# A change to a kernel

A Trainium2 kernel in raw Bass. Each change is traced through the code before it is run; then its result is given, and at the end why.

## The inputs

From the reference program:

~~~python
kernel_name = 'mk_adaln_d2_jaxref_r8_d8c63c'
~~~

The reference program's inputs, by name, type and shape:

~~~text
L0_attn_x: float32 [16, 256, 128]
L0_attn_Wattn: float32 [128, 384]
L0_attn_battn: float32 [384]
L0_attn_Wproj: float32 [128, 128]
L0_attn_bproj: float32 [128]
L0_attn_embk: float32 [128, 8]
L0_attn_embv: float32 [128, 8]
L0_ffn_gate_w: float32 [128, 8]
L0_ffn_c_fc: float32 [8, 128, 512]
L0_ffn_fc_bias: float32 [8, 1, 512]
L0_ffn_c_proj: float32 [8, 512, 128]
L0_ffn_proj_bias: float32 [8, 1, 128]
L0_c: float32 [16, 128]
L0_wmod: float32 [128, 768]
L1_attn_wq: float32 [128, 128]
L1_attn_bq: float32 [128]
L1_attn_wk: float32 [128, 128]
L1_attn_bk: float32 [128]
L1_attn_wv: float32 [128, 128]
L1_attn_bv: float32 [128]
L1_attn_wo: float32 [128, 128]
L1_attn_bo: float32 [128]
L1_attn_wi1: float32 [64, 128]
L1_attn_bi1: float32 [64]
L1_attn_wi2: float32 [1, 64]
L1_attn_bi2: float32 [1]
L1_ffn_Wr: float32 [128, 8]
L1_ffn_br: float32 [8]
L1_ffn_Wi: float32 [8, 128, 512]
L1_ffn_bi: float32 [8, 512]
L1_ffn_Wg: float32 [8, 128, 512]
L1_ffn_bg: float32 [8, 512]
L1_ffn_Wo: float32 [8, 512, 128]
L1_ffn_bo: float32 [8, 128]
L1_ffn_gamma: float32 [8, 128]
L1_ffn_beta: float32 [8, 128]
L1_c: float32 [16, 128]
L1_wmod: float32 [128, 768]
~~~

## The kernel

This version passes the check below. Parts that the changes do not touch are left out, as marked.

~~~python
from contextlib import ExitStack
import concourse.bass as bass
from concourse import mybir
ALU = mybir.AluOpType
ACT = mybir.ActivationFunctionType
AX = mybir.AxisListType
F32 = mybir.dt.float32
I32 = mybir.dt.int32
U32 = mybir.dt.uint32
BF16 = mybir.dt.bfloat16
P = 128
B, T, C, H = 16, 256, 128, 16
HD = C // H
NTOK = B * T
NT = NTOK // P
CH = 512
NCH = NTOK // CH
# ... lines 18 to 25 left out
E = 8
def view(ap, offset, dims):
    return bass.AP(ap.tensor, ap.offset + offset, [list(ap.ap[0])] + dims)
def wait(eng, sem, value):
    if isinstance(value, int) and value <= 0:
        return
    eng.wait_ge(sem, value)
def phase_semaphore(nc, k, name):
# ... lines 34 to 48 left out
def norm_phase(nc, k, name, layer, beside, r, counted):
    with ExitStack() as ctx:
        def sb(n, s, dt=F32):
            return ctx.enter_context(nc.sbuf_tensor(n + name, s, dt))
        def sem(n):
            return phase_semaphore(nc, k, n + name)
# ... lines 55 to 63 left out
        block = ctx.enter_context(nc.Block())
# ... lines 65 to 76 left out
        def _(pe):
            def turn_back(c):
                wait_normed(pe, c)
                wait(pe, h_ready, c - 1)
                for j in range(4):
                    m = pe.transpose(ps_out[:, c % 2, j * P:(j + 1) * P], normed[:, c % 3, j * P:(j + 1) * P], k.ident[:, :])
                m.then_inc(back, 1)
            def rows(c):
                pe.wait_ge(h_ready, c + 1)
                if c == 0:
                    pe.wait_ge(ident_copied, 2)
                for u in (2 * c, 2 * c + 1):
                    wait(pe, r.rows_act if (u - 3) % 2 == 0 else r.rows_dve, (u - 3) // 2 + 1)
                    for t in (2 * u, 2 * u + 1):
                        m = pe.matmul(ps_rows[:, u % 3, t % 2 * (C + E):(t % 2 + 1) * (C + E)], k.hT[:, t * P:(t + 1) * P],
                                      ident_w[:, :], start=True, stop=True)
                    m.then_inc(rows_turned, 1)
            for n in range(NCH + 1):
                if chunk(n):
                    turn_back(n)
                if chunk(n - 1):
                    rows(n - 1)
# ... lines 99 to 193 left out
def spread(sp, a, b, paced=None):
# ... lines 195 to 211 left out
def open_phase(nc, d, k, a):
    with ExitStack() as ctx:
        def sb(n, s, dt=F32):
            return ctx.enter_context(nc.sbuf_tensor(n, s, dt))
        def sem(n):
            return phase_semaphore(nc, k, n)
# ... lines 218 to 239 left out
        x_in = [sem(f"x_in{i}") for i in range(NCH)]
# ... lines 241 to 253 left out
        a.q_out = [sem(f"q_out{n}") for n in range(NCH)]
        block = ctx.enter_context(nc.Block())
        EARLY = 4
        @block.sync
        def _(sp):
# ... lines 259 to 271 left out
            sp.dma_start(bv[:, :], bass.AP(d["L0_attn_battn"].tensor, 2 * C, [[0, P], [1, C]])).then_inc(w_in, 16)
# ... lines 273 to 278 left out
            sp.dma_start(a.ev_line[0:NREL, :], bass.AP(emb_v.tensor, (NREL - 1) * HD, [[0, NREL], [1, HD]])).then_inc(line_out, 16)
            sp.dma_start(a.ev_line[2 * NREL:3 * NREL, :], bass.AP(emb_v.tensor, 0, [[0, NREL], [1, HD]])).then_inc(line_out, 16)
# ... lines 281 to 284 left out
            for l, name in enumerate(("L0_attn_bproj", "L1_attn_bo")):
                sp.dma_start(proj_bias[:, l, :], bass.AP(d[name].tensor, 0, [[0, B], [1, C]])).then_inc(bias_in, 16)
# ... lines 287 to 298 left out
            sp.dma_start(a.ev[:, :], bass.AP(a.ev_line.tensor, 0, [[HD, P], [1, T * HD]])).then_inc(table_in, 16)
# ... lines 300 to 477 left out
        def _(dve):
# ... lines 479 to 542 left out
            for i in range(2, NCH + 3):
                if i < NCH:
# ... lines 545 to 555 left out
def rel_attention_phase(nc, k, a):
    with ExitStack() as ctx:
        def sb(n, s, dt=F32):
            return ctx.enter_context(nc.sbuf_tensor(n, s, dt))
        def sem(n):
            return phase_semaphore(nc, k, n)
# ... lines 562 to 570 left out
        gates, wproj = sb("gates0", [P, 2, 2, C]), sb("wproj_b0", [P, 2, C])
# ... lines 572 to 580 left out
        inv_copied, y_ready, projd, added = (sem(n) for n in ("inv_copied", "y_ready", "projd", "added"))
        wproj_ready, x_biased, stats_ready = (sem(n) for n in ("wproj_ready", "x_biased", "stats_ready_x"))
        gates_in = [sem(f"gates_in0{i}") for i in range(2)]
        summed, inv_ready, inv_spread, inv_turned = (sem(n) for n in ("summed", "inv_ready", "inv_spread", "inv_turned"))
        folded = sem("folded")
        block = ctx.enter_context(nc.Block())
        PAIRS = NP * B
        STEPS = PAIRS + NP + 1
        def exists(m):
            return 0 <= m < PAIRS
# ... lines 591 to 618 left out
        def _(sp):
            def gate_rows(b):
                wait(sp, wproj_ready, b - 1)
                wait(sp, x_biased, b - 1)
                sp.dma_start(gates[:, b % 2, :, :], bass.AP(k.gate_dram.tensor, 6 * C * b, [[0, P], [1, 2 * C]])).then_inc(gates_in[b % 2], 16)
            spread(sp, a, 1)
            sp.wait_ge(a.gates_out, 32)
            for b in range(2, B):
                if b % 2 == 0:
                    sp.wait_ge(a.q_out[b // 2], 16)
                sp.wait_ge(a.rel_ready, b - 1)
                gate_rows(b - 2)
                spread(sp, a, b, score)
            gate_rows(B - 2)
            gate_rows(B - 1)
        @block.gpsimd
        def _(pool):
# ... lines 636 to 648 left out
            def gate_weights(b):
                pool.wait_ge(gates_in[b % 2], 16 * (b // 2 + 1))
                wait(pool, projd, b - 1)
                pool.tensor_tensor(wproj[:, b % 2, :], a.wproj[:, :], gates[:, b % 2, 0, :], ALU.mult).then_inc(wproj_ready, 1)
                xs = k.x[:, 2 * b:2 * b + 2, :]
                pool.tensor_tensor(xs, xs, view(gates[:, b % 2, 1, :], 0, [[0, 2], [1, C]]), ALU.add).then_inc(x_biased, 1)
# ... lines 655 to 662 left out
            for m in range(STEPS):
# ... lines 664 to 672 left out
                elif j == 1:
                    if b + 1 < B:
                        rel(pool, a, b + 1)
                elif j == 2:
# ... lines 677 to 681 left out
        def _(pe):
# ... lines 683 to 759 left out
            def project(b):
                pe.wait_ge(y_ready, b + 1)
# ... lines 762 to 766 left out
            for m in range(STEPS):
# ... lines 768 to 780 left out
                elif j == 1:
# ... lines 782 to 787 left out
                elif j == 2:
# ... lines 789 to 809 left out
        def _(dve):
# ... lines 811 to 825 left out
            def normalize(b):
# ... lines 827 to 830 left out
                dve.tensor_tensor(y_T[:, b % 2, :], ps_y[:, 0, :], inv_y[:, :], ALU.mult).then_inc(y_ready, 1)
# ... lines 832 to 897 left out
def sparse_loads(sp, d, a):
# ... lines 899 to 906 left out
    sp.dma_start(a.bi2[:, :], bass.AP(d["L1_attn_bi2"].tensor, 0, [[0, P], [1, 1]]),
                 allow_slow_non_contiguous=True).then_inc(a.w_in, 16)
    for i, name in enumerate(("bk", "bv")):
        sp.dma_start(a.bkv[:, i * C:(i + 1) * C],
                     bass.AP(d["L1_attn_" + name].tensor, 0, [[0, P], [1, C]])).then_inc(a.w_in, 16)
    sp.wait_ge(a.w_in, 16 * 11)
TINY = 2.0 ** -126
def middle_phase(nc, k, r, a):
    with ExitStack() as ctx:
        def sb(n, s, dt=F32):
            return ctx.enter_context(nc.sbuf_tensor(n, s, dt))
        def sem(n):
            return phase_semaphore(nc, k, n)
# ... lines 920 to 922 left out
        before = sb("before", [P, 2, T])
        got, rows_in = r.got, r.rows_in
        both = sb("both", [P, 2, 4, C])
        stats = sb("stats1", [P, 4, 6])
        moments = k.moments
        std, rstd, shift = sb("std1", [P, NT]), sb("rstd1", [P, NT]), sb("shift1", [P, NT])
# ... lines 929 to 932 left out
        imp_col = sb("imp_col", [P, NT])
# ... lines 934 to 940 left out
        part_ready, both_ready, gated, added = sem("part_ready"), sem("both_ready"), sem("gated_m"), sem("added0")
        gates, gates_in = r.gates, r.gates_in
        stats_ready, var_ready, std_ready = sem("stats_ready_m"), sem("var_ready_m"), sem("std_ready_m")
        rstd_ready, shift_ready, norm_done = sem("rstd_ready_m"), sem("shift_ready_m"), sem("norm_done_m")
        back, h_ready, const_ready = sem("back_m"), sem("h_ready_m"), sem("const_ready_m")
        w_turned, w_copied, wi2_ready, pool_step = sem("w_turned1"), sem("w_copied1"), sem("wi2_ready"), sem("pool_step_m")
        q_ready, kv_ready, hid_ready, imp_ready = sem("q_ready1"), sem("kv_ready1"), sem("hid_ready1"), sem("imp_ready1")
        q_copied, kv_copied, hid_copied, imp_copied = sem("q_copied1"), sem("kv_copied1"), sem("hid_copied1"), sem("imp_copied1")
        col_turned, col_ready, ranked, bq_ready = sem("col_turned"), sem("col_ready"), sem("ranked"), sem("bq_ready")
        block = ctx.enter_context(nc.Block())
# ... lines 951 to 970 stand in the diff
            step(pool.memset(a.head_mask[:, :], 1.0))
            for p in range(4):
                m = a.head_mask[4 * HD * p:4 * HD * (p + 1), :]
                step(pool.affine_select(out=m, in_=m, compare_op=ALU.is_ge, fill=0.0, base=0,
                                        pattern=[[-HD, 4]], channel_multiplier=1))
                step(pool.affine_select(out=m, in_=m, compare_op=ALU.is_ge, fill=0.0, base=HD - 1,
# ... lines 977 to 984 stand in the diff
                pe.wait_ge(norm_done, n + 1)
                wait(pe, h_ready, n)
                for j in range(4):
                    m = pe.transpose(ps_out[:, j * P:(j + 1) * P], normed[:, n % 2, j * P:(j + 1) * P], k.ident[:, :])
# ... lines 989 to 1026 left out
                if chunk(i - 3):
                    keys_values(i - 3, 0)
                    importance(i - 3)
                if chunk(i - 3):
                    keys_values(i - 3, 1)
# ... lines 1032 to 1038 stand in the diff
                    act.activation(part[:, n % 2, j, :], got[:, 0, t, :], ACT.Copy, scale=r.weight[:, t:t + 1]).then_inc(part_ready, 1)
            def deviation(n):
                act.wait_ge(var_ready, n + 1)
                act.activation(std[:, 4 * n:4 * n + 4], moments[:, 4 * n:4 * n + 4, 1], ACT.Sqrt,
                               bias=k.eps[:, 0:1]).then_inc(std_ready, 1)
# ... lines 1044 to 1086 left out
                    importance(i - 3)
                if chunk(i - 1):
                    deviation(i - 1)
                    normalize(i - 1)
# ... lines 1091 to 1096 stand in the diff
                dve.wait_ge(added, n + 1)
                wait(dve, var_ready, n)
                dve.nop(nofuse=True)
                for j in range(4):
# ... lines 1101 to 1107 left out
            def weigh(n):
                wait(dve, added, n - 1)
                dve.wait_ge(part_ready, 4 * (n + 1))
                for j in range(4):
                    t = 4 * n + j
                    dve.scalar_tensor_tensor(out=both[:, n % 2, j, :], in0=got[:, 1, t, :], scalar=r.weight[:, NT + t:NT + t + 1],
                                             in1=part[:, n % 2, j, :], op0=ALU.mult, op1=ALU.add).then_inc(both_ready, 1)
# ... lines 1115 to 1126 left out
            def rank(n):
                dve.wait_ge(col_turned, n + 1)
                if n == 0:
                    dve.wait_ge(const_ready, 1)
# ... lines 1131 to 1171 left out
def sparse_attention_phase(nc, k, a):
    with ExitStack() as ctx:
        def sb(n, s, dt=F32):
            return ctx.enter_context(nc.sbuf_tensor(n, s, dt))
        def sem(n):
            return phase_semaphore(nc, k, n)
# ... lines 1178 to 1189 left out
        gates, wo = sb("gates1", [P, B, 2, C]), sb("wo_b1", [P, 2, C])
# ... lines 1191 to 1197 left out
        y_done, inv_copied, y_ready, projd = (sem(n) for n in ("y_done1", "inv_copied1", "y_ready1", "projd1"))
        added, biased = sem("added1"), sem("biased1")
        gates_in, wo_ready = sem("gates_in1"), sem("wo_ready1")
# ... lines 1201 to 1204 left out
        block = ctx.enter_context(nc.Block())
        k_at, v_at, out_at = 0, P, 2 * P
        ROUNDS = 2 * B
        def exists(m):
            return 0 <= m < ROUNDS
# ... lines 1210 to 1212 left out
        def _(sp):
            sp.dma_start(gates[:, :, :, :].rearrange("p b i c -> p b (i c)"),
                         bass.AP(k.gate_dram.tensor, 3 * C, [[0, P], [6 * C, B], [1, 2 * C]])).then_inc(gates_in, 16)
            sp.wait_ge(values_clear, 1)
            for b in range(B):
                sp.wait_ge(v_ready, b + 1)
                wait(sp, y_ready, b - 2)
                for h, r, n, c, at in pieces:
                    sp.dma_start(view(v_flat[at:at + n, b % 3, c, :, :], HD * h, [[4 * HD, 4], [1, HD]]),
                                 view(v_rows[r:r + n, b % 2, :], HD * h, [[4 * HD, 4], [1, HD]])).then_inc(v_in[b % 2], 16)
        @block.tensor
        def _(pe):
# ... lines 1225 to 1253 left out
            def values(b, parts):
                pe.wait_ge(copied, 2 * CHUNKS * (b + 1))
                pe.wait_ge(v_in[b % 2], 16 * len(pieces) * (b // 2 + 1))
                wait(pe, y_ready, b)
# ... lines 1258 to 1266 left out
            def project(b):
                pe.wait_ge(y_ready, b + 1)
# ... lines 1269 to 1294 left out
        def _(dve):
# ... lines 1296 to 1310 left out
            def normalize(b):
                dve.wait_ge(inv_copied, b + 1)
                dve.tensor_tensor(y_T[:, b % 2, :], ps_y[:, 0, :], inv_y[:, :], ALU.mult).then_inc(y_ready, 1)
# ... lines 1314 to 1369 left out
        def _(pool):
# ... lines 1371 to 1395 left out
            def gate_weights(b):
                wait(pool, projd, b - 1)
                if b == 0:
                    pool.wait_ge(gates_in, 16)
                pool.tensor_tensor(wo[:, b % 2, :], a.wo_T[:, :], gates[:, b, 0, :], ALU.mult).then_inc(wo_ready, 1)
                xs = k.x[:, 2 * b:2 * b + 2, :]
                pool.tensor_tensor(xs, xs, view(gates[:, b, 1, :], 0, [[0, 2], [1, C]]), ALU.add).then_inc(biased, 1)
# ... lines 1403 to 1420 left out
TOPK = 2
FF = 4 * C
FK = FF // P
CAPACITY = int(1.25 * NTOK * TOPK / E)
XS = 2 * P
MAXH = NTOK // P
SC = NTOK * TOPK // P + E - 1
PAIR_TILES = (SC - E) // 2
XTILES = PAIR_TILES + SC - 2 * PAIR_TILES
def halves(j):
    return 2 if j < PAIR_TILES else 1
def first_half(j):
    return 2 * min(j, PAIR_TILES) + max(j - PAIR_TILES, 0)
KT = TOPK * NT
def route_tables(nc, k, r, name, gate_w, gate_b, weights):
    r.w_in, r.const_ready, pool_step = (phase_semaphore(nc, k, n + name) for n in ("w_in", "const_ready", "pool_step"))
# ... lines 1437 to 1439 left out
    def beside(block):
        @block.sync
        def _(sp):
            sp.dma_start(r.w[:, :], gate_w).then_inc(r.w_in, 16)
            if gate_b is not None:
                sp.dma_start(r.bias[:, :], bass.AP(gate_b.tensor, 0, [[0, P], [1, E]])).then_inc(r.w_in, 16)
            for f, (_, b) in enumerate(weights.fc):
                for g in range(FK):
                    sp.dma_start(r.fc_biases[:, :, f, g], b[:, g * P:(g + 1) * P].rearrange("e p -> p e"),
                                 allow_slow_non_contiguous=True).then_inc(r.tables_in, 16)
            for i, t in enumerate(weights.rows):
                sp.dma_start(r.out_rows[:, i, :, :], bass.AP(t.tensor, 0, [[0, P], [1, E * C]])).then_inc(r.tables_in, 16)
            for n in range(NCH):
                sp.wait_ge(r.rows_act, n + 1)
                sp.wait_ge(r.rows_dve, n + 1)
                sp.dma_start(k.h_dram.rearrange("(n p) c -> p n c", p=P)[:, 4 * n:4 * n + 4, :],
                             r.rows[:, 4 * n:4 * n + 4, 0:C]).then_inc(r.h_stored, 16)
        @block.gpsimd
        def _(pool):
            step = Chain(pool, pool_step)
            def count(out, pattern, base=0, channel_multiplier=0):
                step(pool.iota(out, pattern, base=base, channel_multiplier=channel_multiplier,
                               allow_small_or_imprecise_dtypes=True))
            step(pool.memset(r.later[:, :], 0.0))
            step(pool.affine_select(out=r.later[:, :], in_=r.later[:, :], compare_op=ALU.is_gt, fill=-1.0, base=0,
                                    pattern=[[1, P]], channel_multiplier=-1))
            count(r.prio[:, :], [[-1, E]], base=E)
            count(r.steps[:, :, :], [[0, E], [P, MAXH]])
            count(r.lane[:, :], [[1, P]])
            count(r.column[:, :], [[1, SC]])
            count(r.choice_id[:, :], [[P, KT]], base=1, channel_multiplier=1)
            count(r.slot_id[:, :], [[P, SC]], base=TOPK * NTOK + 1, channel_multiplier=1)
            count(r.tile_no[:, 0:PAIR_TILES, :], [[2, PAIR_TILES], [0, E]])
            count(r.tile_no[:, PAIR_TILES:XTILES, :], [[1, XTILES - PAIR_TILES], [0, E]], base=2 * PAIR_TILES)
            pool.sem_inc(r.const_ready, 1)
    return beside
GROUP = 8
def route_phase(nc, k, r, name, biased, capacity, weights):
    with ExitStack() as ctx:
        def sb(n, s, dt=F32):
            return ctx.enter_context(nc.sbuf_tensor(n + name, s, dt))
        def sem(n):
            return phase_semaphore(nc, k, n + name)
        logit = r.rows[:, :, C:C + E]
        hit = sb("hit", [P, TOPK, NT, E])
        eq = sb("eq", [P, NT, E])
        top = sb("top", [P, TOPK, NT])
        best = sb("best", [P, NT])
        gap = sb("gap", [P, NT])
        upto = sb("upto", [P, KT, E])
        rank = sb("rank_e", [P, KT, E])
        ranked = sb("ranked_e", [P, KT, E])
        keep = sb("keep", [P, KT])
        need = sb("need", [P, E])
        pairs_i, odd_i = sb("pairs_i", [P, E], I32), sb("odd_i", [P, E], I32)
        pairs, odd = sb("pairs", [P, E]), sb("odd", [P, E])
        past, past_odd = sb("past", [P, E]), sb("past_odd", [P, E])
        bound, top_half = sb("bound", [P, E]), sb("top_half", [P, 1])
        start, last = sb("start", [P, E]), sb("last", [P, E])
        late = sb("late", [P, KT, E])
        past_all = sb("past_all", [P, XTILES])
# ... lines 1501 to 1507 stand in the diff
        column_hit = sb("column_hit", [P, 2 * GROUP, SC])
        owner_T = sb("owner_T", [SC, P])
        owner = sb("owner", [P, SC])
        token_f, second, free = sb("token_f", [P, SC]), sb("second", [P, SC]), sb("free", [P, SC])
# ... lines 1512 to 1519 left out
        block = ctx.enter_context(nc.Block())
        @block.sync
        def _(sp):
            if r.resident:
                for e in range(E):
                    for f, (w, _) in enumerate(weights.fc):
                        sp.dma_start(r.fc[:, e, f, :], w[e, :, :]).then_inc(r.weights_in, 16)
                    sp.dma_start(r.proj[:, e, :, :], weights.proj[e, :, :].rearrange("(f p) c -> p f c", p=P)).then_inc(r.weights_in, 16)
            sp.wait_ge(r.h_stored, 16 * NCH)
        @block.tensor
        def _(pe):
            pe.wait_ge(r.const_ready, 1)
            pe.wait_ge(hit_ready, 1)
            h = hit[:, :, :, :].rearrange("p c t e -> p (c t e)")
            pe.matmul(ps[:, 0, :], later[:, :], h, start=True, stop=False)
            pe.wait_ge(upto_ready, 1)
            pe.matmul(ps[:, 1, 0:E], k.ones[:, :], upto[:, KT - 1, :], start=True, stop=True).then_inc(total_ready, 1)
            pe.matmul(ps[:, 0, :], k.ones[:, :], upto[:, :, :].rearrange("p n e -> p (n e)"), start=False, stop=True).then_inc(rank_ready, 1)
            for n in range(KT):
                if n % GROUP == 0:
                    pe.wait_ge(lane_ready, n // GROUP + 1)
                pe.wait_ge(column_ready, n + 1)
                pe.matmul(ps[0:SC, 2, 0:P], column_hit[:, n % (2 * GROUP), :], lane_hit[:, n // GROUP % 2, n % GROUP, :],
                          start=n == 0, stop=n == KT - 1).then_inc(placed, 1)
            pe.wait_ge(owner_copied, 1)
            pe.transpose(ps[:, 0, 0:SC], owner_T[:, :], k.ident[0:SC, 0:SC]).then_inc(owner_turned, 1)
        @block.scalar
        def _(act):
            act.wait_ge(gap_ready, 1)
            act.activation(gap[:, :], gap[:, :], ACT.Exp).then_inc(exp_ready, 1)
            for n in range(KT):
                if n % GROUP == 0:
                    act.wait_ge(eq_ready, n // GROUP + 1)
                wait(act, placed, n - 2 * GROUP + 1)
                act.activation(column_hit[:, n % (2 * GROUP), :], column_eq[:, n // GROUP % 2, n % GROUP, :], ACT.Copy,
                               scale=choice_id[:, n:n + 1]).then_inc(column_ready, 1)
            act.wait_ge(placed, KT)
            act.activation(owner_T[:, :], ps[0:SC, 2, 0:P], ACT.Copy).then_inc(owner_copied, 1)
        @block.vector
        def _(dve):
            step = Chain(dve, dve_step)
            def over_e(v, n=NT):
                return view(v, 0, [[1, n], [0, E]])
            def for_all(v, n=NT):
                return view(v, 0, [[0, n], [1, E]])
            dve.wait_ge(r.rows_act, NCH)
            dve.wait_ge(r.const_ready, 1)
# ... lines 1567 to 1569 left out
            for c in range(TOPK):
# ... lines 1571 to 1581 left out
            for e in range(E):
                m = dve.tensor_tensor_scan(view(upto[:, :, :], e, [[E, KT]]), k.ones[:, 0:KT],
                                           view(hits, e, [[E, KT]]), 0.0, ALU.mult, ALU.add)
# ... lines 1585 to 1588 left out
            step(dve.reciprocal(r.weight[:, 0:NT], best[:, :]))
            step(dve.tensor_tensor(r.weight[:, NT:KT], r.weight[:, 0:NT], gap[:, :], ALU.mult))
# ... lines 1591 to 1611 left out
            step(dve.tensor_tensor(late[:, :, :], place, for_all(bound[:, :], KT), ALU.is_ge))
            step(dve.tensor_tensor(late[:, :, :], late[:, :, :], for_all(last[:, :], KT), ALU.mult))
            step(dve.tensor_tensor(rank[:, :, :], place, for_all(start[:, :], KT), ALU.add))
            step(dve.tensor_tensor(rank[:, :, :], rank[:, :, :], late[:, :, :], ALU.add))
            step(dve.tensor_tensor(ranked[:, :, :], rank[:, :, :], hits, ALU.mult))
            step(dve.tensor_reduce(slot[:, :], ranked[:, :, :], AX.X, ALU.add))
            step(dve.tensor_copy(slot_i[:, :], slot[:, :]))
            step(dve.tensor_scalar(part_i[:, 0, :], slot_i[:, :], P.bit_length() - 1, None, ALU.logical_shift_right))
            step(dve.tensor_scalar(part_i[:, 1, :], slot_i[:, :], P - 1, None, ALU.bitwise_and))
            step(dve.tensor_copy(part_f[:, :, :], part_i[:, :, :]))
            for g in range(KT // GROUP):
                wait(dve, column_ready, GROUP * (g - 1))
                dve.tensor_tensor(column_eq[:, g % 2, :, :], view(column[:, :], 0, [[0, GROUP], [1, SC]]),
                                  view(part_f[:, 0, :], GROUP * g, [[1, GROUP], [0, SC]]), ALU.is_equal).then_inc(eq_ready, 1)
# ... lines 1626 to 1629 left out
            reached = view(late[:, 0, :], 0, [[E, XTILES], [1, E]])
            step(dve.tensor_scalar(past_all[:, :], view(at, 0, [[E, XTILES]]), top_half[:, 0:1], -float(E), ALU.is_ge, ALU.mult))
            step(dve.tensor_tensor(reached, at, for_all(past[:, :], XTILES), ALU.is_ge))
            step(dve.tensor_tensor(at, at, for_all(past_odd[:, :], XTILES), ALU.is_ge))
# ... lines 1634 to 1641 left out
            step(dve.tensor_copy(owner[:, :], ps[:, 0, 0:SC]))
# ... lines 1643 to 1650 left out
UNROLL = 4
ROWS = 8
LEAD = 2
def choice_rows(sp, k, r, n):
    for c in range(TOPK):
        first = c * NT + 4 * n
        sp.dma_start(r.got[:, c, 4 * n:4 * n + 4, :],
                     k.y_dram.rearrange("(n p) c -> p n c", p=P)[:, first:first + 4, :]).then_inc(r.rows_in[n], 16)
def expert_phase(nc, k, r, name, weights, gated, ahead):
# ... lines 1660 to 1663 left out
    with ExitStack() as ctx:
        def sb(n, s, dt=F32):
            return ctx.enter_context(nc.sbuf_tensor(n + name, s, dt))
        def sem(n):
            return phase_semaphore(nc, k, n + name)
        fc = sb("fc", [P, UNROLL, nf, FF])
        proj = sb("proj", [P, UNROLL, FK, C])
        fc_bias = sb("fc_bias", [P, UNROLL, nf * FK])
# ... lines 1672 to 1675 left out
        act2 = sb("act2", [P, 2, FK, XS]) if gated else None
        y = sb("y", [P, UNROLL, 2, C])
# ... lines 1678 to 1680 left out
        if gated:
# ... lines 1682 to 1690 left out
        w_in = [sem(f"w_in{i}_") for i in range(UNROLL)]
        x_in = [sem(f"x_in{i}_") for i in range(ROWS)]
        x_turned, x_copied, fc_ready, act_ready = sem("x_turned"), sem("x_copied"), sem("fc_ready"), sem("act_ready")
        g_ready, out_ready, out_read, y_ready = sem("g_ready"), sem("out_ready"), sem("out_read"), sem("y_ready")
        stored = [sem(f"stored{i}_") for i in range(UNROLL)]
        block = ctx.enter_context(nc.Block())
        def exists(j):
# ... lines 1698 to 1703 stand in the diff
        def _(sp):
            if gated:
                sp.wait_ge(halved, 1)
            else:
                sp.wait_ge(tables_in, 16 * (nf * FK + nr))
            for j in range(0 if resident else XTILES):
                s = j % UNROLL
                wait(sp, out_ready, j - UNROLL + 1)
                e = sp.value_load(r.expert[0:1, j:j + 1], min_val=0, max_val=E - 1)
                for f, (w, _) in enumerate(weights.fc):
                    sp.dma_start(fc[:, s, f, :], w[bass.ds(e, 1), :, :].rearrange("o p f -> (o p) f")).then_inc(w_in[s], 16)
                sp.dma_start(proj[:, s, :, :], weights.proj[bass.ds(e, 1), :, :].rearrange("o (f p) c -> p (o f) c", p=P)).then_inc(w_in[s], 16)
                sp.dma_start(fc_bias[:, s, :], fc_biases[:, bass.ds(e, 1), :, :]).then_inc(w_in[s], 16)
# ... lines 1717 to 1725 stand in the diff
            def first_layer(n):
                slot, w = n % UNROLL, P * halves(n)
                if resident:
                    pe.wait_ge(w_copied, n + 1)
                else:
                    pe.wait_ge(w_in[slot], 16 * nw * count(n))
                pe.wait_ge(x_copied, n + 1)
                for g in range(2):
                    for l in range(nf):
                        wait(pe, act_ready, 2 * nf * (n - 1) + g * nf + l + 1)
                        for f in (2 * g, 2 * g + 1):
                            m = pe.matmul(ps_h[:, l, g, f % 2, 0:w], fc[:, slot, l, f * P:(f + 1) * P], x_T[:, slot % 2, 0:w],
                                          start=True, stop=True)
                        m.then_inc(fc_ready, 1)
            def turn(n):
                slot = n % ROWS
                pe.wait_ge(x_in[slot], 16 * moved(n, ROWS))
                wait(pe, x_copied, n)
                for h in range(halves(n)):
                    m = pe.transpose(ps_x[:, h * P:(h + 1) * P], x_rows[:, slot, h, :], k.ident[:, :])
                m.then_inc(x_turned, 1)
            def second_layer(j):
                s = j % UNROLL
                pe.wait_ge(g_ready if gated else act_ready, 2 * j + 2)
                wait(pe, out_read if gated else y_ready, j - 1)
                for h in range(halves(j)):
# ... lines 1752 to 1755 left out
            for j in range(-2, XTILES):
# ... lines 1757 to 1763 left out
        def _(act):
            def copy_weights(n):
                s = n % UNROLL
                wait(act, out_ready, n - UNROLL + 1)
                wait(act, act_ready, 2 * nf * (n - UNROLL + 1))
                e = act.value_load(r.expert[0:1, n:n + 1], min_val=0, max_val=E - 1)
                act.activation(fc[:, s, :, :].rearrange("p l f -> p (l f)"), r.fc[:, bass.ds(e, 1), :, :].rearrange("p o l f -> p (o l f)"), ACT.Copy)
                act.activation(fc_bias[:, s, :], fc_biases[:, bass.ds(e, 1), :, :].rearrange("p o l f -> p (o l f)"), ACT.Copy)
                act.activation(proj[:, s, :, :].rearrange("p f c -> p (f c)"), r.proj[:, bass.ds(e, 1), :, :].rearrange("p o f c -> p (o f c)"),
                               ACT.Copy).then_inc(w_copied, 1)
            if resident:
                act.wait_ge(r.weights_in, 16 * E * (nf + 1))
                act.wait_ge(tables_in, 16 * (nf * FK + nr))
                if gated:
# ... lines 1778 to 1780 left out
            for n in range(-1, XTILES + 1):
                if exists(n):
                    if resident:
                        act.wait_ge(w_copied, n + 1)
                    slot, w = n % UNROLL, P * halves(n)
                    for g in range(2):
                        for l in range(nf):
# ... lines 1788 to 1790 left out
                            for f in (2 * g, 2 * g + 1):
                                m = act.activation(out[:, slot % 2, f, 0:w], ps_h[:, l, g, f % 2, 0:w],
                                                   ACT.Tanh if l else ACT.Gelu, scale=0.5 if l else 1.0,
                                                   bias=fc_bias[:, slot, l * FK + f:l * FK + f + 1])
                            m.then_inc(act_ready, 1)
                n = n + 1
                if exists(n):
                    act.wait_ge(x_turned, n + 1)
                    wait(act, fc_ready, 2 * nf * (n - 1))
                    act.activation(x_T[:, n % 2, 0:P * halves(n)], ps_x[:, 0:P * halves(n)], ACT.Copy).then_inc(x_copied, 1)
# ... lines 1801 to 1803 left out
        def _(dve):
            dve.wait_ge(tables_in, 16 * (nf * FK + nr))
            if gated:
                dve.tensor_scalar(fc_biases[:, :, 1, :], fc_biases[:, :, 1, :], 0.5, None, ALU.mult).then_inc(halved, 1)
            def gate(n, g):
                slot, w = n % 2, P * halves(n)
                dve.wait_ge(act_ready, 4 * n + 2 * g + 2)
                a1 = act1[:, slot, 2 * g:2 * g + 2, 0:w]
                dve.scalar_tensor_tensor(out=a1, in0=act2[:, slot, 2 * g:2 * g + 2, 0:w], scalar=1.0, in1=a1,
                                         op0=ALU.add, op1=ALU.mult).then_inc(g_ready, 1)
            def rows(j):
                e = dve.value_load(r.expert[0:1, bass.ds(j, 1)], min_val=0, max_val=E - 1)
                return [view(out_rows[:, i, bass.ds(e, 1), :], 0, [[1, C]]) for i in range(nr)]
# ... lines 1817 to 1823 stand in the diff
                out_b, = rows(j)
                dve.wait_ge(out_ready, j + 1)
                y_free(j)
                dve.tensor_tensor(y[:, s, 0:halves(j), :], ps_o[:, s % 2, 0:P * halves(j)].rearrange("p (h c) -> p h c", c=C),
                                  each(out_b, j), ALU.add).then_inc(y_ready, 1)
            def residual(j, out_b):
                s = j % UNROLL
                n = halves(j)
# ... lines 1832 to 1847 left out
            def normalize(j, gamma, beta):
                s = j % UNROLL
                dve.wait_ge(inv_ready, j + 1)
                y_free(j)
                for h in range(halves(j)):
# ... lines 1853 to 1856 left out
                for h in range(halves(j)):
                    m = dve.scalar_tensor_tensor(out=y[:, s, h, :], in0=y[:, s, h, :], scalar=inv_std[:, s % 2, h:h + 1],
                                                 in1=beta, op0=ALU.mult, op1=ALU.add)
                m.then_inc(y_ready, 1)
            held = {}
            for j in range(-1, XTILES + 1):
                if gated:
                    if exists(j):
                        held[j] = rows(j)
                    if exists(j + 1):
                        gate(j + 1, 0)
                    if exists(j):
                        residual(j, held[j][0])
                    if exists(j + 1):
                        gate(j + 1, 1)
                    if exists(j - 1):
                        normalize(j - 1, held[j - 1][1], held[j - 1][2])
                elif exists(j):
                    finish(j)
        @block.gpsimd
        def _(pool):
            if gated:
                pool.memset(exponent[:, :], -0.5).then_inc(exponent_ready, 1)
                pool.wait_ge(exponent_ready, 1)
            def gather(j):
                slot = j % ROWS
                for h in range(halves(j)):
                    c = first_half(j) + h
                    pool.indirect_dma_start(out=x_rows[:, slot, h, :], out_offset=None, in_=k.h_dram,
                                            in_offset=bass.IndirectOffsetOnAxis(ap=r.token[:, c:c + 1], axis=0)).then_inc(x_in[slot], 16)
            def scatter(j):
                slot = j % UNROLL
                pool.wait_ge(y_ready, j + 1)
                pool.nop(nofuse=True)
                for h in range(halves(j)):
                    c = first_half(j) + h
                    pool.indirect_dma_start(out=k.y_dram, out_offset=bass.IndirectOffsetOnAxis(ap=r.dest[:, c:c + 1], axis=0),
                                            in_=y[:, slot, h, :], in_offset=None).then_inc(stored[slot], 16)
# ... lines 1895 to 1902 stand in the diff
                if exists(j + ROWS):
# ... lines 1904 to 1910 stand in the diff
                if gated and exists(j - 1):
                    scatter(j - 1)
def final_phase(nc, d, k, r):
    with ExitStack() as ctx:
        def sb(n, s, dt=F32):
            return ctx.enter_context(nc.sbuf_tensor(n, s, dt))
        def sem(n):
            return phase_semaphore(nc, k, n)
        got, rows_in = r.got, r.rows_in
        part = ctx.enter_context(nc.psum_tensor("ps_part_f", [P, 3, 4, C], F32))
        both = sb("both_f", [P, 3, 4, C])
        part_ready, both_ready, gated, added = sem("part_ready_f"), sem("both_ready_f"), sem("gated_f"), sem("added_f")
        gates, gates_in, stored = r.gates, r.gates_in, sem("stored_f")
        block = ctx.enter_context(nc.Block())
        def chunk(n):
            return 0 <= n < NCH
        @block.scalar
        def _(act):
            for n in range(NCH):
                act.wait_ge(rows_in[n], 16 * TOPK)
                wait(act, both_ready, 4 * (n - 2))
                for j in range(4):
                    t = 4 * n + j
                    act.activation(part[:, n % 3, j, :], got[:, 0, t, :], ACT.Copy, scale=r.weight[:, t:t + 1]).then_inc(part_ready, 1)
        @block.vector
        def _(dve):
            def weigh(n):
                wait(dve, added, n - 2)
                dve.wait_ge(part_ready, 4 * (n + 1))
                for j in range(4):
                    t = 4 * n + j
                    dve.scalar_tensor_tensor(out=both[:, n % 3, j, :], in0=got[:, 1, t, :], scalar=r.weight[:, NT + t:NT + t + 1],
                                             in1=part[:, n % 3, j, :], op0=ALU.mult, op1=ALU.add).then_inc(both_ready, 1)
            def add(n):
                dve.wait_ge(gated, n + 1)
                xs = k.x[:, 4 * n:4 * n + 4, :]
                dve.tensor_tensor(xs, xs, both[:, n % 3, :, :], ALU.add).then_inc(added, 1)
            for i in range(NCH + 1):
                if chunk(i):
                    weigh(i)
                if chunk(i - 1):
                    add(i - 1)
        @block.gpsimd
        def _(pool):
            pool.wait_ge(gates_in, 16)
            for n in range(NCH):
                pool.wait_ge(both_ready, 4 * (n + 1))
                y = view(both[:, n % 3, 0, :], 0, [[2 * C, 2], [C, 2], [1, C]])
                pool.tensor_tensor(y, y, view(gates[:, 2 * n, :], 0, [[C, 2], [0, 2], [1, C]]), ALU.mult).then_inc(gated, 1)
        @block.sync
        def _(sp):
            for n in range(LEAD, NCH):
                choice_rows(sp, k, r, n)
            out = d["out"].rearrange("(n p) c -> p n c", p=P)
            for n in range(NCH):
                sp.wait_ge(added, n + 1)
                sp.dma_start(out[:, 4 * n:4 * n + 4, :], k.x[:, 4 * n:4 * n + 4, :]).then_inc(stored, 16)
            sp.wait_ge(stored, 16 * NCH)
def experts(nc, d, k, name, layer, gate_w, gate_b, capacity, weights, gated, ahead, then):
    with ExitStack() as ctx:
        def sb(n, s, dt=F32):
            return ctx.enter_context(nc.sbuf_tensor(n + name, s, dt))
# ... lines 1973 to 1978 stand in the diff
        r.fc_biases, r.out_rows = sb("fc_biases", [P, E, len(weights.fc), FK]), sb("out_rows", [P, len(weights.rows), E, C])
        with ExitStack() as early:
            def tb(n, s):
                return early.enter_context(nc.sbuf_tensor(n + name, s, F32))
            k.hT = tb("hT", [P, NTOK])
            r.w, r.bias, r.prio, r.later = tb("gate_w", [P, E]), tb("gate_b", [P, E]), tb("prio", [P, E]), tb("earlier", [P, P])
            r.steps, r.tile_no = tb("steps", [P, E, MAXH]), tb("tile_no", [P, XTILES, E])
            r.lane, r.column = tb("lane", [P, P]), tb("column", [P, SC])
            r.choice_id = tb("choice_id", [P, KT])
            r.slot_id = tb("slot_id", [P, SC])
            r.rows = tb("h_rows", [P, NT, C + E])
            norm_phase(nc, k, "_n" + name, layer, route_tables(nc, k, r, name, gate_w, gate_b, weights), r, layer == 0)
            route_phase(nc, k, r, name, gate_b is not None, capacity, weights)
        r.got = sb("got", [P, TOPK, NT, C])
        r.gates, r.gates_in, r.gates_at = sb("gates", [P, B, C]), phase_semaphore(nc, k, "gates_in_" + name), (3 * layer + 2) * C
        r.rows_in = [phase_semaphore(nc, k, f"rows_in{n}_" + name) for n in range(NCH)]
        expert_phase(nc, k, r, "_x" + name, weights, gated, ahead)
# ... lines 1996 to 2002 left out
def layers_between(nc, d, k):
    with ExitStack() as ctx:
        def sb(n, s, dt=F32):
            return ctx.enter_context(nc.sbuf_tensor(n, s, dt))
        a = Place()
        a.qT, a.kv = sb("qT1", [P, NTOK]), sb("kv1", [P, NT, 2 * C])
        a.wo_T = sb("wo_T", [P, C])
        a.rank, a.places = sb("rank", [P, NT]), sb("places", [P, KEPT])
        a.head_mask = sb("head_mask1", [P, 4])
        with ExitStack() as early:
# ... lines 2013 to 2018 left out
            a.w_in = phase_semaphore(nc, k, "w_in1")
# ... lines 2020 to 2036 left out
def build(nc, d):
    with ExitStack() as ctx:
        def sb(n, s, dt=F32):
            return ctx.enter_context(nc.sbuf_tensor(n, s, dt))
        k = Place()
        k.semaphores = []
        k.ident, k.ones, k.eps = sb("ident", [P, P]), sb("ones", [P, P]), sb("eps", [P, 1])
        k.mod = sb("mod", [P, 2, 4, B])
        k.x = sb("x", [P, NT, C])
        k.moments = sb("moments_x", [P, NT, 2])
        k.gate_dram = nc.dram_tensor("gate_dram", (B, 2, 3, C), F32, kind="Internal").ap()
        k.h_dram = nc.dram_tensor("h_dram", (NTOK, C), F32, kind="Internal").ap()
        k.y_dram = nc.dram_tensor("y_dram", (TOPK * NTOK + SC * P, C), F32, kind="Internal").ap()
        layer0_attention(nc, d, k)
        layers_between(nc, d, k)
        layer1_experts(nc, d, k)
def layer0_attention(nc, d, k):
    with ExitStack() as ctx:
        def sb(n, s, dt=F32):
            return ctx.enter_context(nc.sbuf_tensor(n, s, dt))
        a = Place()
        a.ev_line = nc.dram_tensor("ev_line", (3 * NREL, HD), F32, kind="Internal").ap()
        a.q_dram = nc.dram_tensor("q_dram", (P, NTOK), F32, kind="Internal").ap()
        a.qT, a.kT, a.v = sb("qT0", [P, NTOK]), sb("kT0", [P, NTOK]), sb("v0", [P, NT * C])
# ... lines 2061 to 2065 left out
        a.row_no, a.row_part, a.row_t = sb("row_no", [P, 1], I32), sb("row_part", [P, 1], I32), sb("row_t", [P, 1])
# ... lines 2067 to 2090 left out
def kernel(**inputs):
# ... lines 2092 to 2096 left out
    for name in INPUTS:
        arrays[name] = np.ascontiguousarray(inputs[name])
        d[name] = nc.dram_tensor(name, arrays[name].shape, F32, kind="ExternalInput").ap()
    d["x"] = d["L0_attn_x"].rearrange("b t c -> (b t) c")
    out = nc.dram_tensor("out", (B, T, C), F32, kind="ExternalOutput").ap()
# ... lines 2102 to 2104 left out
~~~

## The check

Each version is built for the chip and then run in the instruction-level simulator with its race detector on. The run must end, and the outputs must be finite and agree with the reference within bounds. A version can fail by a data race, a semaphore race, a deadlock, NaN or inf, wrong values, a read of memory that it has not written, or a refusal by the build. The simulator fills memory that was never written with NaN and refuses most reads of bytes that still belong to an earlier tile. The race detector takes semaphore waits and drains, with what follows from them, as order. Queue order serves between TensorE's matmuls and transposes, except in the row-tile case below; on another engine it does not order a compute instruction's write after an earlier compute instruction's read, whatever the distance. It also counts as data races, when nothing orders them, two engines on one PSUM bank and 32-partition quadrant, reads included; two matmuls from different row tiles of one tiling mode into one bank and quadrant; and two Pool instructions in which different Q7 cores both read or both write the same 16 partitions, the cores being counted from each operand's start partition. A wait on an engine's compute instruction covers its earlier compute instructions. Most reads of SBUF or PSUM bytes last written under another tensor's name are refused, padding included.

## Change 1, to the kernel above

~~~diff
--- before.py
+++ after.py
@@ -951,20 +951,17 @@
         STEPS = NCH + 5
         def chunk(n):
             return 0 <= n < NCH
-        @block.sync
-        def _(sp):
-            for n in range(LEAD, NCH):
-                choice_rows(sp, k, r, n)
         @block.gpsimd
         def _(pool):
             step = Chain(pool, pool_step)
-            def gate(n):
-                pool.wait_ge(both_ready, 4 * (n + 1))
-                if n == 0:
-                    pool.wait_ge(gates_in, 16)
-                y = view(both[:, n % 2, 0, :], 0, [[2 * C, 2], [C, 2], [1, C]])
-                pool.tensor_tensor(y, y, view(gates[:, 2 * n, :], 0, [[C, 2], [0, 2], [1, C]]), ALU.mult).then_inc(gated, 1)
-            gate(0)
+            def choices(n):
+                for t in range(4 * n, 4 * n + 4):
+                    for c in range(TOPK):
+                        pool.indirect_dma_start(out=got[:, c, t, :], out_offset=None, in_=k.y_dram,
+                                                in_offset=bass.IndirectOffsetOnAxis(ap=r.slot[:, c * NT + t:c * NT + t + 1], axis=0)
+                                                ).then_inc(rows_in[n], 16)
+            choices(0)
+            choices(1)
             step(pool.memset(before[:, :, :], -TINY))
             step(pool.affine_select(out=before[:, :, :], in_=before[:, :, :], compare_op=ALU.is_gt, fill=0.0, base=0,
                                     pattern=[[P, 2], [-1, T]], channel_multiplier=1))
@@ -977,8 +974,8 @@
                                         pattern=[[HD, 4]], channel_multiplier=-1))
             pool.iota(a.places[:, :], [[1, KEPT]], base=0, channel_multiplier=0,
                       allow_small_or_imprecise_dtypes=True).then_inc(const_ready, 1)
-            for n in range(1, NCH):
-                gate(n)
+            for n in range(2, NCH):
+                choices(n)
         @block.tensor
         def _(pe):
             def to_columns(n):
@@ -1032,7 +1029,7 @@
         @block.scalar
         def _(act):
             def weigh(n):
-                act.wait_ge(rows_in[n], 16 * TOPK)
+                act.wait_ge(rows_in[n], 16 * TOPK * 4)
                 wait(act, both_ready, 4 * (n - 1))
                 for j in range(4):
                     t = 4 * n + j
@@ -1091,6 +1088,11 @@
         @block.vector
         def _(dve):
             def statistics(n):
+                dve.wait_ge(both_ready, 4 * (n + 1))
+                if n == 0:
+                    dve.wait_ge(gates_in, 16)
+                y = view(both[:, n % 2, 0, :], 0, [[2 * C, 2], [C, 2], [1, C]])
+                dve.tensor_tensor(y, y, view(gates[:, 2 * n, :], 0, [[C, 2], [0, 2], [1, C]]), ALU.mult).then_inc(gated, 1)
                 dve.wait_ge(gated, n + 1)
                 xs = k.x[:, 4 * n:4 * n + 4, :]
                 dve.tensor_tensor(xs, xs, both[:, n % 2, :, :], ALU.add).then_inc(added, 1)
@@ -1501,7 +1503,7 @@
         more = sb("more", [P, E, MAXH])
         slot = sb("slot_f", [P, KT])
         tile_e = sb("tile_e", [P, XTILES])
-        slot_i, part_i = sb("slot_i", [P, KT], I32), sb("part_i", [P, 2, KT], I32)
+        slot_i, part_i = r.slot, sb("part_i", [P, 2, KT], I32)
         part_f = sb("part_f", [P, 2, KT])
         lane_hit = sb("lane_hit", [P, 2, GROUP, P])
         column_eq = sb("column_eq", [P, 2, GROUP, SC])
@@ -1698,6 +1700,8 @@
             return 0 <= j < XTILES
         def count(j):
             return j // UNROLL + 1
+        def arrived(j):
+            return moved(j) if gated else count(j) if j >= 0 else 0
         def moved(j, ring=UNROLL):
             return sum(halves(i) for i in range(j % ring, j + 1, ring)) if j >= 0 else 0
         @block.sync
@@ -1717,9 +1721,14 @@
             if ahead:
                 ahead(sp)
             sp.dma_start(r.gates[:, :, :], bass.AP(k.gate_dram.tensor, r.gates_at, [[0, P], [6 * C, B], [1, C]])).then_inc(r.gates_in, 16)
+            for j in range(0 if gated else XTILES):
+                sp.wait_ge(y_ready, j + 1)
+                c, n = first_half(j), halves(j)
+                sp.dma_start(k.y_dram[c * P:(c + n) * P, :].rearrange("(h p) c -> p h c", p=P),
+                             y[:, j % UNROLL, 0:n, :]).then_inc(stored[j % UNROLL], 16)
             for i in range(UNROLL):
-                sp.wait_ge(stored[i], 16 * moved(XTILES - 1 - (XTILES - 1 - i) % UNROLL))
-            for n in range(LEAD):
+                sp.wait_ge(stored[i], 16 * arrived(XTILES - 1 - (XTILES - 1 - i) % UNROLL))
+            for n in range(LEAD if gated else 0):
                 choice_rows(sp, k, r, n)
         @block.tensor
         def _(pe):
@@ -1817,7 +1826,7 @@
             def each(row, j):
                 return view(row, 0, [[0, halves(j)], [1, C]])
             def y_free(j):
-                wait(dve, stored[j % UNROLL], 16 * moved(j - UNROLL))
+                wait(dve, stored[j % UNROLL], 16 * arrived(j - UNROLL))
                 dve.nop(nofuse=True)
             def finish(j):
                 s = j % UNROLL
@@ -1895,8 +1904,6 @@
             for j in range(ROWS):
                 gather(j)
             for j in range(XTILES + 1):
-                if not gated and exists(j - 1):
-                    scatter(j - 1)
                 if gated and exists(j):
                     pool.wait_ge(var_ready, j + 1)
                     pool.tensor_tensor(inv_std[:, j % 2, 0:halves(j)], moments[:, j % 2, 0:halves(j), 1], exponent[:, 0:halves(j)], ALU.pow).then_inc(inv_ready, 1)
@@ -1904,7 +1911,7 @@
                     if gated:
                         pool.wait_ge(out_read, j + 1)
                         pool.nop(nofuse=True)
-                    elif j == 0:
+                    else:
                         pool.wait_ge(x_turned, j + 1)
                         pool.nop(nofuse=True)
                     gather(j + ROWS)
@@ -1973,6 +1980,7 @@
         r = Place()
         r.weight, r.expert = sb("weight", [P, KT]), sb("expert", [P, XTILES], I32)
         r.token, r.dest = sb("token", [P, SC], I32), sb("dest", [P, SC], I32)
+        r.slot = sb("slot", [P, KT], I32)
         r.resident = True
         if r.resident:
             r.fc, r.proj = sb("fc_all", [P, E, len(weights.fc), FF]), sb("proj_all", [P, E, FK, C])
~~~

### Trace

1. The hunks, in order.
- Middle phase, SP: the `choice_rows` loop is removed. Pool: `gate` is removed; `choices(n)` gathers `got[:, c, t, :]` from `k.y_dram` by `r.slot`, onto `rows_in[n]`.
- Pool tail: `choices(2..7)` replaces `gate(1..7)`.
- ACT `weigh`: the `rows_in[n]` wait becomes 16·2·4.
- DVE `statistics`: takes over the gate multiply on `both`; touches `both_ready`, `gates_in`, `gated`.
- Route phase: `slot_i` becomes `r.slot`.
- Expert phase: new helper `arrived`.
- Expert SP: when not gated, direct stores of `y` to `y_dram` on `stored[j % 4]`; final waits use `arrived`; early `choice_rows` only when gated.
- `y_free` uses `arrived`.
- Pool: the ungated `scatter` is removed.
- Pool: the `x_turned` wait before `gather(j + ROWS)` now holds for every j.
- `experts`: allocates `r.slot`, [P, 64] I32.

2. Constants. NT = 32, NCH = 8, KT = 64, SC = 64 + 7 = 71, PAIR_TILES = 63 // 2 = 31, XTILES = 31 + 71 − 62 = 40. The middle phase is taken to follow the ungated layer, as the diff implies; the call at lines 1996 to 2036 is left out. The final phase and the gated path keep `moved`, `scatter` and `choice_rows`.

3. Do the stores stay in bounds and disjoint? j = 0 writes rows 0 to 255, j = 30 has c = 60 and writes halves 60 and 61, j = 31 has c = 62 and n = 1, j = 39 has c = 70 and ends at row 71·128 = 9088. `y_dram` has 8192 + 9088 rows. Each half is written once, and all rows below 9088 are written.

4. Does `stored` count right? One DMA per j adds 16. `y_free(4)` waits `stored[0] >= 16 * count(0)` = 16; `y_free(21)` waits `stored[1] >= 16 * count(17)` = 80, matching stores 1, 5, 9, 13, 17; `y_free(39)` waits `stored[3] >= 16 * count(35)` = 144, nine stores. For j < 4 `arrived` gives 0 and `wait` returns. The SP final wait: i = 0 gives j = 39 − 39 % 4 = 36, count 10, value 160; i = 3 gives j = 39, also 160. Ten stores per slot match.

5. Can two stores be in flight on one `stored` semaphore? The Trainium skill, DMA: Bandwidth & Descriptors, warns that a later DMA can fill an earlier one's count. Store j + 4 waits `y_ready >= j + 5`, raised by `finish(j + 4)`, which ran `y_free` on store j's full count. One store per slot is in flight. The same wait orders the overwrite of `y[:, s]` after the store's read, and `sp.wait_ge(y_ready, j + 1)` orders the read after the write.

6. Does SP block anything? `resident` is True, so the weight loop is empty. `ahead(sp)` and the gates DMA come first. The printed end of `sparse_loads` waits only on its own `a.w_in`. `finish(4)` needs store 0, which needs only `y_ready >= 1`. The chain has no cycle.

7. The waits lost with `scatter`. `scatter(j - 1)` waited `y_ready >= j`, which covered the reuse of `x_rows`. Now `gather(j + 8)` writes slot j % 8 after `x_turned >= j + 1`, raised by the last transpose of `turn(j)`, the reader of that slot; matmuls complete in program order. On `x_in[slot]`, `turn(j)` passed `16 * moved(j, ROWS)` before gather j + 8 issues, so the new increments follow that wait. j = 0 waits 1, j = 31 waits 32 for gather 39; `turn(j)` needs only gather j, issued earlier. Closed.

8. Is `r.slot` written before use, under its name? `step(dve.tensor_copy(slot_i[:, :], slot[:, :]))` writes all 64 columns into the tensor named `"slot" + name`, allocated in the outer context of `experts` beside `r.weight`, which the middle phase already reads. It lies outside `early`, so `got` cannot take its bytes. The name differs from `slot_f`. Growth is 256 bytes less the removed local tile. An I32 index is the form `r.token` has.

9. Does `slot` name the right row? `part_i` splits it into column `slot >> 7` and lane `slot & 127`. `owner_T[column, lane]` receives the choice id, and is transposed to `owner[lane, column]`. `gather` fills partition p of half c from `r.token[p, c]`. The store pattern `(h p) c -> p h c` puts that result at row (c + h)·128 + p, which is the slot. Choice index `c * NT + t` matches `r.weight[:, NT + t]` and the old `first = c * NT + 4 * n`. The mapping agrees.

10. What of choices dropped for capacity? If a dropped choice had no slot of its own, the gather would fetch another token's row. CAPACITY = 1280, `keep` exists, and lines 1591 to 1611 and the capacity passed for this layer are left out. The column one-hot is built from the same slot for all 64 choices with no printed mask, so distinct slots per choice are needed already for `owner`. The printed lines show no fault.

11. Are the gathers ordered after the stores? SP ends the expert block waiting on all four `stored` totals of 160; the gathers stand in the next block, on Pool. Before, the ordering for n < 2 was SP's own queue, for later n the same SP queue. Now it rests on the block boundary. The printed code needs that boundary to order engines: Pool reads `r.token`, written by DVE in the route phase, with no wait, and `sp.wait_ge(r.h_stored, 16 * NCH)` ends the route block to guard Pool's gathers from `h_dram` in the next. The new case has exactly that shape, and the SP final wait closes it.

12. `rows_in[n]`. Four tiles × two choices = 8 DMAs = 128 = 16·2·4. Only the total is waited for, and no early `choice_rows` adds to it when ungated. DVE reads `got[:, 1]` after `part_ready >= 4(n + 1)`, which follows ACT's wait. The destinations are disjoint. Repeated source rows are reads only.

13. The gate on DVE. It waits `both_ready >= 4(n + 1)`, raised by DVE's own `weigh(n)`. A hang would follow if `statistics(n)` preceded `weigh(n)`; the old code waited there on `gated`, which needed the same count, so `weigh(n)` comes first. The multiply is followed by `dve.wait_ge(gated, n + 1)` before the add, covering the same-engine read after write. `weigh(n + 2)` rewrites the slot after `added >= n + 1`. n = 0 waits 4 and `gates_in` 16; n = 7 waits 32 and reads gates rows 14 and 15 of 16. Both inputs start at partition 0, have three free dims and are fp32 in SBUF. If the left-out loop places `weigh(n + 1)` earlier, it writes the other slot.

14. Pool neighbours. `choices(0)`, `choices(1)` touch only `got`; the `step` chain touches `before` and `head_mask`. The removed `gate` waits guarded only `both` and `gates`, now on DVE. `const_ready` is raised before `choices(2)`, and Pool waits on nothing, so all 64 gathers issue freely.

15. Weighing. No printed line gives a race, a miscount or a hang. The riskiest new access is the indirect read of `y_dram` through `r.slot`, closed by `sp.wait_ge(stored[i], 16 * arrived(...))` at the block end and by the row mapping of step 9. The remaining doubt is the handling of dropped choices, in unprinted lines. The version is expected to pass.

Verdict before the run: it passes the check (chance of passing: 80 in 100).

### Result

The version failed with a data race.

~~~text
RaceCondition: Serialization hazard (Pool instruction with Q7 core 2 reading SBUF partitions 32-47 then Pool instruction with Q7 core 0 reading SBUF partitions 32-47): the earlier instruction completes at semaphore $134 >= 128 and engine Pool has only waited for $134 >= 0 when the current instruction issues; two Q7 cores both reading, or both writing, the same 16 SBUF partitions at the same time can corrupt data and hang the Pool engine (seen on trn2 hardware). Make the Pool engine wait for the earlier instruction's completion before it issues the current one.
Earlier instruction:
I-14471 :  PL DMACopy out=[dt.float32@got_m0_set+4480:[[8192, 128], [1, 128]]] in=[dt.float32@y_dram_set:[[128, 17280], [1, 128]], dt.int32@slot_m0_set+35:[[64, 128], [1, 1]], R[Pool_last_index_14469]] queue=qPoolDynamic mode=Copy oob_is_err=True cce_op=AluOpType.bypass single_packet=False ant_dge_precooked=False  update:S[rows_in0__m0]+=16
Current instruction:
I-14506 :  PL TensorScalarAffineSelect wait:S[pool_step_m]>=5 out=[dt.float32@head_mask1_set+128:[[4, 32], [1, 4]]] in=[R[Pool_zero], dt.float32@head_mask1_set+128:[[4, 32], [1, 4]]] base=0 pattern=[[-8, 4]] channel_multiplier=1 compare_op=AluOpType.is_ge fill_value=nan  update:S[pool_step_m]++1
~~~

## Trying a fix

The earlier instruction reads `slot_m0` at column 35 = 1 * 32 + 3, so it is the last gather of `choices(0)`: eight DMAs of 16 bring `rows_in0` to 128. The current one starts at `head_mask1` element 128 = 32 * 4, partition 32: the first `affine_select` for p = 1. Its wait for `pool_step_m` at 5 covers only the chain. The gather reads its indices in partitions 32-47 with Q7 core 2; the select, counted from its own start, reads them with core 0. The added early `choices(0)` set this off; `choices(1)` has the same slip, also against p = 2 and 3. A repair must keep gathers out of flight during those selects. Issuing every gather after the step chain does so without waiting for gathered data.

~~~diff
--- before.py
+++ after.py
@@ -961,6 +961,4 @@
                                                 in_offset=bass.IndirectOffsetOnAxis(ap=r.slot[:, c * NT + t:c * NT + t + 1], axis=0)
                                                 ).then_inc(rows_in[n], 16)
-            choices(0)
-            choices(1)
             step(pool.memset(before[:, :, :], -TINY))
             step(pool.affine_select(out=before[:, :, :], in_=before[:, :, :], compare_op=ALU.is_gt, fill=0.0, base=0,
@@ -975,5 +973,5 @@
             pool.iota(a.places[:, :], [[1, KEPT]], base=0, channel_multiplier=0,
                       allow_small_or_imprecise_dtypes=True).then_inc(const_ready, 1)
-            for n in range(2, NCH):
+            for n in range(NCH):
                 choices(n)
         @block.tensor
~~~

Every offset select now completes, through the `pool_step` chain, before the first gather. The `iota` between them starts at partition 0, as do the gathers' index reads, so the cores match. Counts on `rows_in[n]` stay at 128, and Pool's constants wait for nothing, so no cycle arises. `Chain` is unprinted; that it waits after each step is likely from the value 5. Dropped choices and other left-out lines remain a moderate risk of a hidden second fault. Chance of passing: 83 in 100.

The patched version passed the check.

The run confirms that with all gathers after the selects and the `iota` the hazard is gone and no second fault shows; the patched version was not run on a chip. The patch cures the fault: the selects are complete before an index is read. That rests on left-out `Chain` lines, which the forecast calls likely. It gives up the overlap of the first 16 gathers with the constants; gathers on Pool and direct stores stay.

## Why change 1 failed

The rule comes from the check's statement and the message: two unordered Pool instructions race when different Q7 cores both read, or both write, the same 16 partitions, with the cores counted from each operand's start partition, even in different tensors.

In the passing kernel `gate(0)` stood where the first gathers were put. It is a Pool engine instruction, so the later waits on the step semaphore covered it before the selects. A DMA's completion is not covered by such a wait on a later compute instruction.

The message reports corruption and hangs on trn2.

The trace in hindsight. Step 14 went wrong: "`choices(0)`, `choices(1)` touch only `got`; the `step` chain touches `before` and `head_mask`." It left out the index operand `ap=r.slot[...]`, assumed that different tensors cannot conflict, and never applied the check's rule on Q7 cores, which goes by partitions. Step 15's "No printed line gives a race" falls with it: the riskiest new access was the SBUF read of `r.slot`, not the read of `y_dram`.

The step also listed only what the waits of `gate` guarded, and did not ask which later waits would cover the gathers put in its place. "Pool waits on nothing" is loose, since the chain waits on its step semaphore. The counts in steps 2 to 4, 12 and 13 recount correctly. The doubt of step 10 concerns a gather by `r.slot` that the patched version keeps, and its run passed.

To carry over. When an indirect DMA is added to the Pool queue, count its SBUF index as a Pool read, and compare its start partition with those of the Pool instructions that follow before its semaphore is waited for, and of the earlier ones whose completion Pool has not waited for. Under this check, operands that are both read, or both written, and that start at different partitions and overlap need that wait or a drain between them, or the opposite order enforced by a wait, even in different tensors.
